# A change to a kernel

A Trainium2 kernel in raw Bass. Each change is traced through the code before it is run; then its result is given, and at the end why.

## The inputs

From the reference program:

~~~python
kernel_name = 'mk_decoder_postln_d1_seqx_r8_2ddfc9'
~~~

The reference program's inputs, by name, type and shape:

~~~text
x: float32 [16, 128, 256]
ctx_2048: float32 [16, 128, 256]
mask_Bx1xSxS_fk0: float32 [16, 1, 128, 128]
L0_attn_Wqkv: float32 [768, 256]
L0_attn_bqkv: float32 [768]
L0_attn_Wo: float32 [256, 256]
L0_attn_bo: float32 [256]
L0_xattn_Wq: float32 [256, 256]
L0_xattn_Wk: float32 [256, 256]
L0_xattn_Wv: float32 [256, 256]
L0_xattn_Wo: float32 [256, 256]
L0_xattn_gate: float32 [1, 32, 1, 1]
L0_ffn_wq: float32 [256, 2048]
L0_ffn_bq: float32 [2048]
L0_ffn_wk: float32 [256, 2048]
L0_ffn_bk: float32 [2048]
L0_ffn_wv: float32 [256, 2048]
L0_ffn_bv: float32 [2048]
L0_ffn_wo: float32 [2048, 256]
L0_ffn_bo: float32 [256]
L0_ffn_ln1_w: float32 [256]
L0_ffn_ln1_b: float32 [256]
L0_ffn_ln2_w: float32 [256]
L0_ffn_ln2_b: float32 [256]
L0_ffn_w_gate: float32 [256, 4]
L0_ffn_we1: float32 [4, 256, 256]
L0_ffn_be1: float32 [4, 256]
L0_ffn_we2: float32 [4, 256, 256]
L0_ffn_be2: float32 [4, 256]
~~~

## The kernel

This version passes the check below. Parts that the changes do not touch are left out, as marked.

~~~python
from contextlib import ExitStack
import numpy as np
import concourse.bass as bass
from concourse import mybir
F32 = mybir.dt.float32
F32R = mybir.dt.float32r
BF16 = mybir.dt.bfloat16
ALU = mybir.AluOpType
ACT = mybir.ActivationFunctionType
AX = mybir.AxisListType
EPS = 1e-5
VIA = {False: lambda t, i: False, True: lambda t, i: False}
FMAX = 3.4028234663852886e38
NB, S, D = 16, 128, 256
PAIRS_Q = [0, 0, 0, 1, 1, 2]
PAIRS_K = [0, 1, 2, 0, 1, 0]
class Lane:
    def __init__(self):
        self.todo, self.cur, self.rest = [], None, 0
    def busy(self):
        return self.cur is not None or len(self.todo) > 0
    def tick(self, force=False):
        self.rest -= 1
        if self.rest > 0 and not force:
            return
        while self.cur is not None or self.todo:
            if self.cur is None:
                self.cur = self.todo.pop(0)()
            r = next(self.cur, 0)
            if r:
                self.rest = r
                return
            self.cur = None
class Prog:
    def __init__(self, nc, ctx):
        self.nc, self.ctx = nc, ctx
        self.q = {e: [] for e in ("pe", "dve", "act", "pool", "sp")}
        self.sems, self.count, self.seen = {}, {}, {}
    def sem(self, name):
        if name not in self.sems:
            self.sems[name] = self.ctx.enter_context(self.nc.semaphore(name))
            self.count[name] = 0
        return self.sems[name]
    def wait(self, eng, toks):
        for t in toks:
            if t is None:
                continue
            name, v = t
            if self.seen.get((eng, name), 0) < v:
                self.seen[(eng, name)] = v
                s = self.sem(name)
                self.q[eng].append(lambda e, s=s, v=v: e.wait_ge(s, v))
    def op(self, eng, fn, waits=(), inc=None, by=1):
        self.wait(eng, waits)
        if inc is None:
            self.q[eng].append(fn)
            return None
        s = self.sem(inc)
        self.count[inc] += by
        self.q[eng].append(lambda e: fn(e).then_inc(s, by))
        return (inc, self.count[inc])
    def dma(self, out, in_, waits, inc, eng="sp"):
        return self.op(eng, lambda e: e.dma_start(out, in_), waits, inc, 16)
    def emit(self):
        with self.nc.Block() as block:
            def run(name):
                def body(e):
                    for f in self.q[name]:
                        f(e)
                return body
            block.sync(run("sp"))
            block.gpsimd(run("pool"))
            block.scalar(run("act"))
            block.vector(run("dve"))
            block.tensor(run("pe"))
def mm3(P, out, lh, ll, rh, rl, waits, start, stop, inc=None, skip=False):
    tok = None
    for n, (a, b) in enumerate(((lh, rh), (lh, rl), (ll, rh))):
        tok = P.op("pe", lambda e, a=a, b=b, n=n: e.matmul(
            out, a, b, start=start and n == 0, stop=stop and n == 2, skip_group_check=skip),
            waits if n == 0 else (), inc if n == 2 else None)
    return tok
def program(nc, I, out, phases=4, nchunks=8):
    ctx = ExitStack()
    P = Prog(nc, ctx)
    def sb(name, shape, dt=F32, st=ctx):
        return st.enter_context(nc.sbuf_tensor(name, shape, dt))
    bank = [ctx.enter_context(nc.psum_tensor(f"bank{k}", [128, 512], F32)) for k in range(8)]
    free = [() for _ in range(8)]
    X = sb("X", [128, NB, D])
# ... lines 91 to 97 left out
    ve = sb("ve", [128, 8])
    rstd = sb("rstd", [128, 8])
    loads = [P.dma(ident[:, :], I["c_ident"], (), "ld_c"),
             P.dma(causal[:, :], I["c_causal"], (), "ld_c"),
             P.dma(causalT[:, :], I["c_causalT"], (), "ld_c")]
    t_c = loads[-1]
    xv = I["x"].rearrange("b p d -> p b d")
    t_x = [P.dma(X[:, 2 * c:2 * c + 2, :], xv[:, 2 * c:2 * c + 2, :], (), f"ld_x{c}") for c in range(8)]
    t_idb = P.op("dve", lambda e: e.tensor_copy(identb[:, :], ident[:, :]), [t_c], "k_dve")
    t_half = P.op("dve", lambda e: e.memset(mhalf[:, :], -0.5), (), "k_dve")
    xdone = {b: (t_x[b // 2],) for b in range(NB)}
    ln_n = [0]
    ln_free = [() for _ in range(8)]
    z_free = [()]
    def layernorm(src, srcw, dst, dstw, name):
        k = ln_n[0] % 8
        ln_n[0] += 1
        t = P.op("dve", lambda e: e.bn_stats(stat[:, k, :], src), [*srcw, *ln_free[k]], "ln_dve")
        t = P.op("dve", lambda e: e.bn_aggr(mv[:, k, :], stat[:, k, :]), [t], "ln_dve")
        t = P.op("dve", lambda e: e.tensor_scalar(ve[:, k:k + 1], mv[:, k, 1:2], EPS, None, ALU.add), [t], "ln_dve")
        t = P.op("pool", lambda e: e.tensor_tensor(rstd[:, k:k + 1], ve[:, k:k + 1], mhalf[:, 0:1], ALU.pow),
                 [t, t_half], "ln_pool")
        def last():
            t2 = P.op("dve", lambda e: e.tensor_scalar(dst, src, mv[:, k, 0:1], rstd[:, k:k + 1],
                                                       ALU.subtract, ALU.mult), [t, *dstw], name)
            ln_free[k] = (t2,)
            return t2
        return last
    st_ab = ExitStack()
    STK = sb("stk", [128, 320, 128], BF16, st_ab)
    VPOOL = sb("vpool", [128, 256, 32], F32, st_ab)
    XTh_ = [sb(f"XTh{i}", [128, 2, 256], F32R, st_ab) for i in range(2)]
    XTl_ = [sb(f"XTl{i}", [128, 2, 256], F32R, st_ab) for i in range(2)]
    ab = sb("ab", [128, 2, 256], F32, st_ab)
    tt = sb("tt", [128, 4, 256], F32, st_ab)
    y = sb("y", [128, 2, 256], F32, st_ab)
    z = sb("z", [128, D], F32, st_ab)
    PB = [sb(f"PB{i}", [128, 3, 2, 256], BF16, st_ab) for i in range(2)]
    PT = [sb(f"PT{i}", [128, 512], F32, st_ab) for i in range(3)]
    R = sb("R", [128, 256], F32, st_ab)
    ON = sb("ON", [128, 256], F32, st_ab)
    OS = sb("OS", [128, 256], F32, st_ab)
    OTh = sb("OTh", [128, 256], F32R, st_ab)
    OTl = sb("OTl", [128, 256], F32R, st_ab)
    sc = {"ab": (), "pb": [(), ()], "npb": 0, "y": (), "tt": (), "bank7": False, "ab_held": False}
    xt_free = [(), ()]
    pt_free = [() for _ in range(3)]
    smallf = {"R": (), "ON": (), "OT": (), "XB": ()}
    ahead_lane, split_lane, end_lane, shift_lane, init_lane = Lane(), Lane(), Lane(), Lane(), Lane()
    lanes = (ahead_lane, split_lane, end_lane, shift_lane, init_lane)
    xnext = {}
    pv_done = {}
    B_STACK = [(i + 3) % 5 for i in range(5)]
    B_VP = [("s", 0, 160), ("a", 0, 192), ("s", 1, 224), ("a", 1, 128), ("s", 2, 96), ("a", 2, 0), ("s", 3, 32), ("a", 3, 64)]
    def drain(which):
        while any(l.busy() for l in which):
            for l in which:
                l.tick(True)
    def small_layer(L, nd, nh, adapter, st):
        nI = nh // 8
        w = 32 // nI
        half = nd // 2
        NQ = 32 if adapter else 16
        KR = 128 if adapter else 99
        KS_ = 128 if adapter else 96
        kinds = ("s", "a") if adapter else ("s",)
        U = (2 if adapter else 1) * 2 * nI
        UU = 2 * nI
        NBUF = 5 if adapter else 10
        NVP = 4 if adapter else 10
        CH = 2
        NCH = nchunks
        nkt = 3 if adapter else 2
        tens = ("q", "k", "a")[:nkt]
        def s_(n, shape, dt=F32):
            return sb(L + "_" + n, shape, dt, st)
        Wh = s_("Wh", [128, 2, 1024], F32R)
        Wl = s_("Wl", [128, 2, 1024], F32R)
        if adapter:
            tabs = s_("tabs", [128, 3, 128])
        else:
            tabs = VPOOL[:, 224:248, :].rearrange("p (t a) b -> p t (a b)", t=6)
        if adapter:
            QS = [STK[:, 64 * j:64 * j + 32, :] for j in B_STACK]
            KS = [STK[:, 64 * j + 32:64 * j + 48, :] for j in B_STACK]
            AS = [STK[:, 64 * j + 48:64 * j + 64, :] for j in B_STACK]
            VP = {k: [None] * NVP for k in kinds}
            for k, i, o in B_VP:
                VP[k][i] = VPOOL[:, o:o + 32, :]
            Wst = [VPOOL[:, 160 + 32 * n:192 + 32 * n, :].rearrange("p a b -> p (a b)") for n in range(2)]
        else:
            QS = [STK[:, 32 * i:32 * i + 16, :] for i in range(NBUF)]
            KS = [STK[:, 32 * i + 16:32 * i + 32, :] for i in range(NBUF)]
            VP = {"s": [VPOOL[:, 16 * i:16 * i + 16, :] for i in range(NVP)]}
            AS = None
# ... lines 193 to 200 left out
        if adapter:
            CX = s_("CX", [128, 2, 256])
            MK = [s_(f"MK{i}", [128, 2, 128]) for i in range(2)]
            MT = [s_(f"MT{i}", [128, 2, 128]) for i in range(2)]
# ... lines 205 to 209 left out
        RW = {k: 3 * nd + (6 if adapter and k == "q" else 0) for k in tens}
        DR = {k: [nc.dram_tensor(f"{L}dr{k}{i}", [2, RW[k] * nh * 128], BF16, kind="Internal").ap()
                  for i in range(2)] for k in tens}
        DS = [nc.dram_tensor(f"{L}ds{i}", [len(kinds), 3 * nh, 128], BF16, kind="Internal").ap() for i in range(2)]
# ... lines 214 to 223 left out
        def split_weights():
            for n in range(2):
                ns = slice(n * 1024, n * 1024 + 1024)
                twh = P.op("act", lambda e, n=n, ns=ns: e.activation(Whf[:, ns], Wst[n], ACT.Copy), [tw], "w_act")
                twl = P.op("dve", lambda e, n=n, ns=ns: e.tensor_tensor(Wlf[:, ns], Wst[n], Whf[:, ns].bitcast(F32), ALU.subtract),
                           [twh], "w_dve")
            wtok[:] = [twh, twl]
            if adapter:
                wtok.append(P.op("act", lambda e: e.activation(tg[:, :], gt[:, :], ACT.Tanh), [tw_g], "w_act"))
# ... lines 233 to 252 left out
        def from_a(bufs):
            out_ = []
            for p in bufs:
                last = [b for b in range(2 * nchunks) if b % 10 == p]
                if last:
                    if ("A", "s", last[-1]) not in pv_done:
                        return None
                    out_.append(pv_done[("A", "s", last[-1])])
            return out_ + [wtok_a[1]]
        def init_stack(i):
            p = 2 * B_STACK[i]
            while from_a((p, p + 1)) is None:
                yield 1
            fr = from_a((p, p + 1))
            ts = [P.op("pool", lambda e, T=T: e.memset(T, 0.0), fr, "z_pool") for T in (QS[i], KS[i], AS[i])]
            yield 1
            for T, r in ((KS, 48), (AS, 51)):
                for g in (0, 64):
                    t_ones[i] = P.dma(T[i][g + r:g + r + 3, :, :], ot[0:3, :], [ts[-1]], f"ld_o{i}")
            for k in tens:
                stack_free[(k, i)] = (ts[-1],)
        def init_vp(k, i, o):
            bufs = (o // 16, o // 16 + 1) if o < 160 else ()
            while from_a(bufs) is None or (o == 224 and ("A", 2 * nchunks - 1) not in xnext):
                yield 1
            more = (*a_last["bo"], *a_last["tabs"]) if o == 224 else ()
            vp_free[(k, i)] = (P.op("pool", lambda e: e.memset(VP[k][i], 0.0), [wtok[1], *more, *from_a(bufs)], "z_pool"),)
            yield 1
# ... lines 281 to 284 left out
        def dr_sem(k, i):
            if not adapter:
                return f"dr_{k}{i}"
            p = 2 * B_STACK[i]
            return {"q": f"dr_q{p}", "k": f"dr_k{p}", "a": f"dr_q{p + 1}"}[k]
        st_ready = {}
        cx_free = [()]
        mk_free = [() for _ in range(2)]
        mask_used = {}
        v_ready, m_ready, mt_ready, c_ready = {}, {}, {}, {}
        def load_small(c):
            i = c % 2
            c_ready[c] = P.dma(CX[:, :, :], I["ctx"].rearrange("b p d -> p b d")[:, 2 * c:2 * c + 2, :],
                               cx_free[0], "ld_cx")
        def load_mask(c):
            i = c % 2
            m_ready[c] = P.dma(MK[i][:, :, :], I["mask"].rearrange("b o p k -> p (b o) k")[:, 2 * c:2 * c + 2, :],
                               mk_free[i], f"ld_mk{i}")
        def pieces(c):
            out_ = []
            i2 = c % 2
            g = 6
            xt, xt_last, t_mk = {}, {}, {}
            def transpose_in(n):
                for b in range(2):
                    src = CX[:, b, :] if n else X[:, 2 * c + b, :]
                    sw = (c_ready[c],) if n else xdone[2 * c + b]
                    for t in range(2):
                        tk = P.op("pe", lambda e, t=t, src=src, b=b: e.transpose(
                            bank[g][:, t * 256 + b * 128:t * 256 + b * 128 + 128], src[:, t * 128:t * 128 + 128], ident[:, :]),
                            [*sw, *free[g], t_c], "xt_pe" if (b, t) == (1, 1) else None)
                if n:
                    cx_free[0] = (tk,)
                    if c + 1 < NCH:
                        load_small(c + 1)
                gh = XTh[n][:, :, :].rearrange("p a b -> p (a b)")
                gl = XTl[n][:, :, :].rearrange("p a b -> p (a b)")
                yield 1
                t1 = P.op("act", lambda e: e.activation(gh, bank[g][:, :], ACT.Copy), [tk, *xt_free[n]], "xt_act")
                yield 1
                t2 = P.op("dve", lambda e: e.tensor_tensor(gl, bank[g][:, :], gh.bitcast(F32), ALU.subtract),
                          [t1, *xt_free[n]], "xt_dve")
                free[g] = (t2,)
                xt[n] = (t1, t2)
                yield 1
            def masks():
                while c >= 2 and c - 2 not in mask_used:
                    yield 1
                for b in range(2):
                    tk = P.op("pe", lambda e, b=b: e.transpose(bank[g][:, b * 128:b * 128 + 128], MK[i2][:, b, :], ident[:, :]),
                              [t_mk[0], *free[g], t_c], "mt_pe" if b else None)
                yield 1
                t1 = P.op("act", lambda e: e.activation(MT[i2][:, :, :].rearrange("p a b -> p (a b)"), bank[g][:, 0:256], ACT.Copy),
                          [tk, *mask_used.get(c - 2, ())], "mt_act")
                free[g] = (t1,)
                mt_ready[c] = (t1, t_mk[0])
            def clamp():
                mkf = MK[i2][:, :, :].rearrange("p a b -> p (a b)")
                t_mk[0] = P.op("dve", lambda e: e.tensor_scalar(mkf, mkf, -FMAX, None, ALU.max), [m_ready[c]], "mk_dve")
                yield 1
            def project(ti):
                k = tens[ti]
                n = 1 if ti == 2 else 0
                col0 = 0 if ti == 0 else 256
                for hf in range(2):
                    for t in range(2):
                        cs = slice(col0 + hf * 128, col0 + hf * 128 + 128)
                        tk = mm3(P, bank[g][:, hf * 256:hf * 256 + 256], Wh[:, t, cs], Wl[:, t, cs],
                                 XTh[n][:, t, :], XTl[n][:, t, :], [*wtok, *xt[n], *free[g]],
                                 t == 0, t == 1, "pj_pe" if (hf, t) == (1, 1) else None)
                    yield 1
                while sc["ab_held"]:
                    yield 1
                sc["ab_held"] = True
                tev = []
                for hf in range(2):
                    if adapter:
                        f = lambda e, hf=hf: e.activation(ab[:, hf, :], bank[g][:, hf * 256:hf * 256 + 256], ACT.Copy,
                                                          scale=1.0 if ti else float(1.0 / np.sqrt(8.0)))
                    else:
                        f = lambda e, hf=hf: e.activation(ab[:, hf, :], bank[g][:, hf * 256:hf * 256 + 256], ACT.Identity,
                                                          bias=bcol[:, 2 * ti + hf:2 * ti + hf + 1])
                    tev.append(P.op("act", f, [tk, *sc["ab"]] + ([] if adapter else [tw_b]), "ab_act"))
                free[g] = (tev[-1],)
                split_lane.todo.append(lambda: split(ti, k, tev[1]))
                yield 2
            def split(ti, k, te):
                pb = sc["npb"] % 2
                sc["npb"] += 1
                if ti == 2:
                    src, e2 = ab, te
                else:
                    src = y
                    v3 = lambda a: a.rearrange("p (b s) -> p b s", b=2)
                    tc = 0 if ti == 0 or adapter else 3
                    v4 = lambda a: a.rearrange("p f (b s) -> p (f b) s", b=2)
                    cosb = tabs[:, tc, :].unsqueeze(1).to_broadcast([128, 4, 128])
                    for hf in range(2):
                        sinb = tabs[:, tc + 1 + hf, :].unsqueeze(1).to_broadcast([128, 2, 128])
                        p1 = P.op("pool", lambda e, hf=hf, sinb=sinb: e.tensor_tensor(
                            v3(tt[:, hf, :]), v3(ab[:, 1 - hf, :]), sinb, ALU.mult), [te, *sc["tt"], tw_t], "rp_pool")
                    d1 = P.op("dve", lambda e: e.tensor_tensor(v4(tt[:, 2:4, :]), v4(ab[:, :, :]), cosb, ALU.mult),
                              [te, *sc["tt"], tw_t], "rp_dve")
                    sc["ab"] = (p1, d1)
                    if not adapter:
                        a_last["tabs"] = (p1, d1)
                    sc["ab_held"] = False
                    e2 = P.op("pool", lambda e: e.tensor_tensor(y[:, :, :], tt[:, 2:4, :], tt[:, 0:2, :], ALU.add),
                              [d1, p1, *sc["y"]], "rp_pool")
                    sc["tt"] = (e2,)
                    yield 2
                h1 = P.op("act", lambda e: e.activation(PB[pb][:, 0, :, :], src[:, :, :], ACT.Copy),
                          [e2, *sc["pb"][pb]], "sp_act")
                h2 = P.op("pool", lambda e: e.tensor_tensor(y[:, :, :], src[:, :, :], PB[pb][:, 0, :, :], ALU.subtract),
                          [h1, *sc["y"]], "sp_pool")
                if ti == 2:
                    sc["ab"] = (h2,)
                    sc["ab_held"] = False
                yield 2
                h3 = P.op("act", lambda e: e.activation(PB[pb][:, 1, :, :], y[:, :, :], ACT.Copy), [h2], "sp_act")
                h4 = P.op("pool", lambda e: e.tensor_tensor(PB[pb][:, 2, :, :], y[:, :, :], PB[pb][:, 1, :, :], ALU.subtract),
                          [h3], "sp_pool")
                sc["y"] = (h4,)
                yield 1
                dr = DR[k][i2]
                wv = dr[:, 0:3 * nd * nh * 128].rearrange("b (a p t) -> b p a t", a=6, p=128)
                for b in range(2):
                    twr = P.dma(wv[b], PB[pb][:, :, :, b * 128:b * 128 + 128].rearrange("p a f t -> p (a f) t"),
                                [h4], f"dw_{k}{i2}")
                sc["pb"][pb] = (twr,)
                yield 2
                rows = dr.rearrange("b (r c) -> b r c", c=nh * 128)
                for b in range(2):
                    i3 = (2 * c + b) % NBUF
                    while (k, i3) not in stack_free:
                        yield 1
                    fr = stack_free.pop((k, i3))
                    T = {"q": QS, "k": KS, "a": AS}[k][i3]
# ... lines 423 to 436 left out
            def values(n, b):
                k = kinds[n]
                bi = (2 * c + b) % NVP
                while (k, bi) not in vp_free:
                    yield 1
                fr = vp_free.pop((k, bi))
                for t in range(2):
                    xs = slice(b * 128, b * 128 + 128)
                    tk = mm3(P, bank[g][:, 0:256], XTh[n][:, t, xs], XTl[n][:, t, xs], Wh[:, t, 512:768], Wl[:, t, 512:768],
                             [*xt[n], *wtok, *free[g]], t == 0, t == 1, "v_pe" if t else None)
                if b:
                    xt_free[n] = (tk,)
                yield 1
                vv = VP[k][bi][:, :, :].rearrange("p (g i) x -> p g i x", i=nI)
                src = bank[g][:, 0:256].rearrange("p (g i x) -> p g i x", i=nI, x=nd)
                for i in range(nI):
                    t1 = P.op("act", lambda e, i=i: e.activation(vv[:, :, i, w * i:w * i + w], src[:, :, i, :], ACT.Copy),
                              [tk, *fr], "v_act")
                free[g] = (t1,)
                v_ready[(k, 2 * c + b)] = t1
                yield 2
            if adapter:
                out_ += [lambda: transpose_in(1)]
            out_ += [lambda: transpose_in(0), lambda: project(0), lambda: project(1)]
            if adapter:
                out_ += [lambda: project(2), clamp, masks]
            for n in range(nkt - 1):
                for b in range(2):
                    out_.append(lambda n=n, b=b: values(n, b))
            return out_
        s_red, pv_last, shift_ready, o_done = {}, {}, {}, {}
        nmf = [(), ()]
        nmT_free = [(), ()]
        nmb_free = [()]
        def unit_of(u):
            b, r = divmod(u, U)
            kd, r = divmod(r, UU)
            t, i = divmod(r, nI)
            return b, kd, t, i, [(nh // 2) * t + nI * j + i for j in range(4)]
        def kst(kd):
            return (KS, AS)[kd] if adapter else KS
        def max_unit(u):
            b, kd, t, i, hs = unit_of(u)
            c, bb = divmod(b, 2)
            i3 = b % NBUF
            ts = slice(0, 128)
            kb = u % 2
            wt = [st_ready[("q", b)], st_ready[("a" if kd else "k", b)], t_ones[i3], *free[kb]]
            for j, h in enumerate(hs):
                tk = P.op("pe", lambda e, j=j, h=h: e.matmul(
                    bank[kb][:, j * 128:j * 128 + 128], QS[i3][0:KS_, h, ts], kst(kd)[i3][0:KS_, h % 16, ts],
                    start=True, stop=True), wt, "s_pe" if j == 3 else None)
            while nmf[b % 2] is None:
                shift_lane.tick(True)
            m = nm[b % 2]
            dst = m[:, kd, t, i, :]
            if kd == 0:
                mk = MK[c % 2][:, bb, :] if adapter else causal[:, :]
                mw = mt_ready[c] if adapter else (t_c,)
                for j in range(4):
                    sl = bank[kb][:, j * 128:j * 128 + 128]
                    tr = P.op("dve", lambda e, j=j, sl=sl: e.tensor_tensor_reduce(
                        out=sl, in0=sl, in1=mk, scale=-1.0, scalar=FMAX, op0=ALU.add, op1=ALU.min,
                        accum_out=dst[:, j:j + 1]), [tk, *mw, *nmf[b % 2]], "m_dve" if j == 3 else None)
            else:
                tr = P.op("dve", lambda e: e.tensor_reduce(dst, bank[kb][:, :].rearrange("p (a b) -> p a b", a=4),
                                                           AX.X, ALU.max, negate=True), [tk, *nmf[b % 2]], "m_dve")
            free[kb] = (tr,)
            if b % 2 == 1 and u % U == UU - 1:
                mk_free[c % 2] = (tr,)
            if u % U == U - 1:
                nmf[b % 2] = None
                shift_lane.todo.append(lambda: shift(b, tr))
        def shift(b, tr):
            c, bb = divmod(b, 2)
            i3 = b % NBUF
            nk = len(kinds)
            W_ = nk * nh
            src = nm[b % 2][:, :, :, :, :]
            t1 = None
            for kd in range(nk):
                for t in range(2):
                    o = t * (nh // 2)
                    t1 = P.op("dve", lambda e, kd=kd, t=t, o=o: e.tensor_copy(
                        nr[:, kd, o:o + nh // 2].rearrange("p (j i) -> p i j", j=4), src[:, kd, t, :, :]),
                        [tr, *nmb_free[0]], "sh_dve")
            nmf[b % 2] = (t1,)
            t2 = P.op("dve", lambda e: e.tensor_copy(nmb[:, :, 0, :], nr[:, :, :]), [t1, *nmb_free[0]], "sh_dve")
            t3 = P.op("dve", lambda e: e.tensor_tensor(nb[:, :, :], nr[:, :, :], nmb[:, :, 0, :], ALU.subtract), [t2], "sh_dve")
            t4 = P.op("dve", lambda e: e.tensor_copy(nmb[:, :, 1, :], nb[:, :, :]), [t3], "sh_dve")
            t5 = P.op("dve", lambda e: e.tensor_tensor(nmb[:, :, 2, :], nb[:, :, :], nmb[:, :, 1, :], ALU.subtract), [t4], "sh_dve")
            yield 2
            while sc["bank7"]:
                yield 1
            sc["bank7"] = True
            g = 7
            gv = bank[g][:, :].bitcast(BF16)
            for kd in range(nk):
                tk = P.op("pe", lambda e, kd=kd: e.transpose(gv[0:3 * nh, kd * 128:kd * 128 + 128],
                                                             nmb[:, kd, :, :].rearrange("p a b -> p (a b)"), identb[:, :]),
                          [t5, t_idb, *free[g]], "sh_pe" if kd == nk - 1 else None)
            nmb_free[0] = (tk,)
            yield 1
            nT = nmT[b % 2]
            ta = P.op("act", lambda e: e.activation(nT[:, :, :].rearrange("p a b -> p (a b)"), gv[0:3 * nh, 0:nk * 128], ACT.Copy),
                      [tk, *nmT_free[b % 2]], "sh_act")
            free[g] = (ta,)
            sc["bank7"] = False
            ds = DS[b % 2]
            td = P.dma(ds.rearrange("k p t -> p k t"), nT[:, :, :], [ta], f"ds{L}{b % 2}")
            nmT_free[b % 2] = (td,)
            yield 1
            dv = ds.rearrange("k (p h) t -> (k p) h t", p=3)
            for hg in range(2 if adapter else 1):
                row = 64 * hg + 48 if adapter else 96
                td = P.dma(QS[i3][row:row + 3 * nk, 16 * hg:16 * hg + 16, :], dv[:, 16 * hg:16 * hg + 16, :], [td],
                           f"dsh{L}{b % 2}")
            shift_ready[b] = td
        def via_pool(t, i):
            return VIA[adapter](t, i)
        def main_unit(u):
            b, kd, t, i, hs = unit_of(u)
            c, bb = divmod(b, 2)
            i3 = b % NBUF
            ts = slice(0, 128)
            kb = 2 + u % 2
            for j, h in enumerate(hs):
                tk = P.op("pe", lambda e, j=j, h=h: e.matmul(
                    bank[kb][:, j * 128:j * 128 + 128], kst(kd)[i3][0:KR, h % 16, ts], QS[i3][0:KR, h, ts],
                    start=True, stop=True), [shift_ready[b], t_ones[i3], *free[kb]], "t_pe" if j == 3 else None)
            pi = u % 3
            if kd == 0:
                mk = (MT[c % 2][:, bb, :] if adapter else causalT[:, :]).unsqueeze(1).to_broadcast([128, 4, 128])
                v4 = lambda a: a.rearrange("p (a b) -> p a b", a=4)
                mw = mt_ready[c] if adapter else (t_c,)
                if via_pool(t, i):
                    tm = P.op("act", lambda e: e.activation(PT[pi][:, :], bank[kb][:, :], ACT.Copy), [tk, *pt_free[pi]], "mt_act")
                    free[kb] = (tm,)
                    tm = P.op("pool", lambda e: e.tensor_tensor(v4(PT[pi][:, :]), v4(PT[pi][:, :]), mk, ALU.add),
                              [tm, *mw], "mt_pool")
                    return pi, tm
                tm = P.op("dve", lambda e: e.tensor_tensor(v4(PT[pi][:, :]), v4(bank[kb][:, :]), mk, ALU.add),
                          [tk, *pt_free[pi], *mw], "mt_dve")
                free[kb] = (tm,)
                te = P.op("act", lambda e: e.activation(PT[pi][:, :], PT[pi][:, :], ACT.Exp), [tm], "e_act")
            else:
                te = P.op("act", lambda e: e.activation(PT[pi][:, :], bank[kb][:, :], ACT.Exp), [tk, *pt_free[pi]], "e_act")
                free[kb] = (te,)
            return te
        def late_exp(pi, tm):
            return P.op("act", lambda e: e.activation(PT[pi][:, :], PT[pi][:, :], ACT.Exp), [tm], "e_act")
        def pv_unit(u, te):
            b, kd, t, i, hs = unit_of(u)
            ob = 4 + (b * len(kinds) + kd) % 2
            k = kinds[kd]
            bi = b % NVP
            first = (t, i) == (0, 0)
            last = (t, i) == (1, nI - 1)
            wt = [te, v_ready[(k, b)], t_one, *free[ob]]
            pi = u % 3
            for den in range(2):
                for j, h in enumerate(hs):
                    lw = ones[:, i, :] if den else VP[k][bi][:, h, :]
                    cs = den * 256 + t * 128
                    tk = P.op("pe", lambda e, j=j, lw=lw, cs=cs, den=den: e.matmul(
                        bank[ob][32 * j:32 * j + 32, cs:cs + 128], lw, PT[pi][:, j * 128:j * 128 + 128],
                        start=first and den == 0, stop=last and den == 1, skip_group_check=True),
                        wt, "pv_pe" if (den, j) == (1, 3) else None)
            pt_free[pi] = (tk,)
# ... lines 606 to 615 left out
        def normalise(b, kd, ob, tk):
# ... lines 617 to 620 left out
                          [tk, *smallf["R"]], "n_dve")
                yield 1
            if adapter and kd:
                for t in range(2):
                    sl = slice(t * 128, t * 128 + 128)
                    t2 = P.op("dve", lambda e, t=t, sl=sl: e.scalar_tensor_tensor(
                        out=ON[:, sl], in0=bank[ob][:, sl], scalar=tg[:, t:t + 1], in1=R[:, sl],
                        op0=ALU.mult, op1=ALU.mult), [t1, wtok[2], *smallf["ON"]], "n_dve")
            else:
                t2 = P.op("dve", lambda e: e.tensor_tensor(dst[:, :], bank[ob][:, 0:256], R[:, :], ALU.mult),
                          [t1, *smallf["ON"], *smallf["XB"]], "n_dve")
            free[ob] = (t2,)
            smallf["R"] = (t2,)
            if adapter and kd == 0:
                yield 1
                return
            if adapter:
                t2 = P.op("pool", lambda e: e.tensor_tensor(ON[:, :], ON[:, :], OS[:, :], ALU.add), [t2], "n_pool")
                yield 1
                t3 = P.op("act", lambda e: e.activation(OTh[:, :], ON[:, :], ACT.Copy), [t2, *smallf["OT"]], "n_act")
                t4 = P.op("pool", lambda e: e.tensor_tensor(OTl[:, :], ON[:, :], OTh[:, :].bitcast(F32), ALU.subtract),
                          [t3, *smallf["OT"]], "n_pool")
            else:
                for t in range(2):
                    sl = slice(t * 128, t * 128 + 128)
                    t3 = P.op("act", lambda e, t=t, sl=sl: e.activation(OTh[:, sl], ON[:, sl], ACT.Identity,
                                                                        bias=bcol[:, 4 + t:5 + t]),
                              [t2, *smallf["OT"]], "n_act")
                for t in range(2):
                    sl = slice(t * 128, t * 128 + 128)
                    t4 = P.op("dve", lambda e, t=t, sl=sl: e.scalar_tensor_tensor(
                        out=OTl[:, sl], in0=ON[:, sl], scalar=bcol[:, 4 + t:5 + t], in1=OTh[:, sl].bitcast(F32),
                        op0=ALU.add, op1=ALU.subtract), [t3, *smallf["OT"]], "n_dve")
            smallf["ON"] = (t3, t4)
            if adapter:
                resid = X[:, b, :]
                rw = xdone[b]
            else:
                resid = OS[:, :]
                rw = (P.op("pool", lambda e: e.tensor_tensor(OS[:, :], X[:, b, :], bo, ALU.add),
                           [*xdone[b], tw_bo, *smallf["XB"]], "xb_pool"),)
                a_last["bo"] = rw
            yield 3 if adapter else 5
            toks = (t3, t4)
            while sc["bank7"]:
                yield 1
            sc["bank7"] = True
            g = 7
            for t in range(2):
                sl = slice(t * 128, t * 128 + 128)
                tk = mm3(P, bank[g][:, 0:256], OTh[:, sl], OTl[:, sl], Wh[:, t, 768:1024], Wl[:, t, 768:1024],
                         [*toks, *free[g]], t == 0, t == 1, "wo_pe" if t else None)
            smallf["OT"] = (tk,)
            yield 1
            tz_ = P.op("dve", lambda e: e.tensor_tensor(z[:, :], bank[g][:, 0:256], resid, ALU.add),
                       [tk, *rw, *z_free[0]], "z_dve")
            free[g] = (tz_,)
            sc["bank7"] = False
            smallf["XB"] = (tz_,)
            fin = layernorm(z[:, :], (tz_,), X[:, b, :], (), "ln_dve")
            yield 1
            tx = fin()
            z_free[0] = (tx,)
            xdone[b] = (tx,)
            xnext[(L, b)] = True
            if adapter:
                saved[b] = P.dma(x2d[b], X[:, b, :], [tx], f"sv{b // 4}")
        NU = NCH * 2 * U
        LAG = U + (10 if adapter else 8)
        ahead = 1 if adapter else 2
        if adapter:
            load_small(0)
            for c in range(min(2, NCH)):
                load_mask(c)
        else:
            for c in range(min(ahead, NCH)):
                ahead_lane.todo += pieces(c)
            drain(lanes)
        delay = 6 if adapter else 0
        pend = {}
        def force():
            for l in lanes:
                l.tick(True)
        def step(s):
            r = s % (2 * U)
            if s < NU and r == delay and s // (2 * U) + ahead < NCH:
                ahead_lane.todo += pieces(s // (2 * U) + ahead)
            if s < NU:
                b, kd = s // U, s % U // UU
                while ("q", b) not in st_ready or ("ak"[kd == 0], b) not in st_ready or (adapter and b // 2 not in mt_ready):
                    force()
                max_unit(s)
            shift_lane.tick()
            end_lane.tick()
            ahead_lane.tick()
            split_lane.tick()
            v = s - LAG
            if 0 <= v < NU:
                while v // U not in shift_ready:
                    shift_lane.tick(True)
                    end_lane.tick(True)
                pend[v] = main_unit(v)
            if isinstance(pend.get(v - 1, ("",))[0], int):
                pend[v - 1] = late_exp(*pend[v - 1])
            end_lane.tick()
            ahead_lane.tick()
            split_lane.tick()
            if 0 <= v - 2 < NU:
                b, kd = (v - 2) // U, (v - 2) % U // UU
                while (kinds[kd], b) not in v_ready or free[4 + (b * len(kinds) + kd) % 2] is None:
                    force()
                pv_unit(v - 2, pend.pop(v - 2))
            shift_lane.tick()
# ... lines 734 to 739 left out
            if adapter and s < NU:
                if r == 0 and 2 <= c < NCH:
                    load_mask(c)
        return dict(step=step, n=NU, steps=NU + LAG + 3, pieces=pieces, split_weights=split_weights, wtok=wtok,
                    init=init_q if adapter else None)
    x2d = nc.dram_tensor("x2", [NB, 128, 256], F32, kind="Internal").ap()
    saved = {}
    layer_free, wtok_a, a_last = [], [], {}
    LA = small_layer("A", 16, 16, False, st_ab)
    wtok_a.extend(LA["wtok"])
    LB = small_layer("B", 8, 32, True, st_ab) if phases >= 2 else None
# ... lines 751 to 792 left out
    def norm(b):
        fins[b] = layernorm(src[:, c * n + b, :], xdone[c * n + b], XN[:, b, :], xn_free[b], "xn_dve")
    def norm2(b):
        tn[b] = fins[b]()
# ... lines 797 to 820 left out
def big_attention(P, nc, I, st, st2, sb, bank, free, X, xdone, ident, causal, t_c, layernorm, layer_free, x2d, saved, nb):
    L = "C"
    enter = tuple(layer_free)
    def s_(n, shape, dt=F32):
        return sb(L + "_" + n, shape, dt, st)
    def k_(n, shape, dt=F32):
        return sb(L + "_" + n, shape, dt, st2)
    W = 2048
    Wh = [k_(f"Wh{i}", [128, W], F32R) for i in range(2)]
    Wl = [k_(f"Wl{i}", [128, W], F32R) for i in range(2)]
    XN = k_("XN", [128, 4, 256])
    XF = k_("XF", [128, 2, 512])
# ... lines 833 to 843 left out
    QK = [s_(f"QK{i}", [128, 2, 512]) for i in range(3)]
    V = [s_(f"V{i}", [128, 4, 256]) for i in range(2)]
    Pt = [s_(f"P{i}", [128, 512]) for i in range(2)]
    PT = s_("PT", [128, 512])
# ... lines 848 to 861 left out
    def load_half(src, n, dst, sem, waits):
        return P.dma(dst, src[:, n * 1024:n * 1024 + 1024], waits, sem)
    def split_half(i, n, src, waits):
        ns = slice(n * 1024, n * 1024 + 1024)
        a = P.op("act", lambda e: e.activation(Wh[i][:, ns], src, ACT.Copy), waits, "w_act")
        b = P.op("dve", lambda e: e.tensor_tensor(Wl[i][:, ns], src, Wh[i][:, ns].bitcast(F32), ALU.subtract), [a], "w_dve")
        wt.setdefault(i, ())
        wt[i] += (a, b)
        return b
    gs = [0]
    def gb():
        gs[0] ^= 1
        g = 6 + gs[0]
        def fr(t=None):
            if t is None:
                return free[g]
            free[g] = (t,)
        return g, fr
# ... lines 880 to 892 left out
    def prepare(c):
        return normed_transposed(P, L, c, 4, X, xdone, wcol, t_w, XN, xn_free, XF, XTh[0], XTl[0],
                                 lambda: (*xt_free[0], *xf_free[0]), bank, gb, ident, t_c, layernorm)
# ... lines 896 to 937 left out
    def scores(u):
        qi, kb, qk = u % 2, u % 2, u % 3
        for b in range(4):
            bs = slice(b * 128, b * 128 + 128)
            tk = P.op("pe", lambda e, bs=bs: e.matmul(bank[kb][:, bs], QK[qk][:, 0, bs], QK[qk][:, 1, bs],
                                                      start=True, stop=True),
                      [ready[(u, 0)], ready[(u, 1)], *free[kb]], "s_pe" if b == 3 else None)
        qk_free[qk] = (tk,)
        for b in range(4):
            sl = bank[kb][:, b * 128:b * 128 + 128]
            tr = P.op("dve", lambda e, b=b, sl=sl: e.tensor_tensor_reduce(
                out=sl, in0=sl, in1=causal[:, :], scale=-1.0, scalar=FMAX, op0=ALU.add, op1=ALU.min,
                accum_out=nm[qi][:, b:b + 1]), [tk, *nmf[qi]], "m_dve" if b == 3 else None)
        return tr
    def exps(u, tr):
        qi = kb = u % 2
        for b in range(4):
            bs = slice(b * 128, b * 128 + 128)
            te = P.op("act", lambda e, b=b, bs=bs: e.activation(Pt[qi][:, bs], bank[kb][:, bs], ACT.Exp, scale=-1.0,
                                                                bias=nm[qi][:, b:b + 1], accum_out=sm[qi][:, b:b + 1]),
                      [tr, *p_free[qi], *smf[qi]], "e_act" if b == 3 else None)
        free[kb] = (te,)
        nmf[qi] = (te,)
        return te
    def soft(u, te):
        qi = u % 2
        td = P.op("dve", lambda e: e.reciprocal(rc[qi][:, :], sm[qi][:, :]), [te, *smf[qi]], "r_dve")
        tp = P.op("pool", lambda e: e.tensor_tensor(
            Pt[qi][:, :].rearrange("p (a b) -> p a b", a=4), Pt[qi][:, :].rearrange("p (a b) -> p a b", a=4),
            rc[qi][:, :].unsqueeze(2).to_broadcast([128, 4, 128]), ALU.mult), [td], "r_pool")
        smf[qi] = (tp,)
        return tp
    def turn(u, tp):
        qi = u % 2
        for b in range(4):
            bs = slice(b * 128, b * 128 + 128)
            tk = P.op("pe", lambda e, bs=bs: e.transpose(bank[2][:, bs], Pt[qi][:, bs], ident[:, :]),
                      [tp, t_c, *free[2]], "t_pe" if b == 3 else None)
        p_free[qi] = (tk,)
        ta = P.op("act", lambda e: e.activation(PT[:, :], bank[2][:, :], ACT.Copy), [tk, *pt_free[0]], "pt_act")
        free[2] = (ta,)
        return ta
    def pv(u, c, ta):
        hp, hh = divmod(u % 16, 2)
        h = 2 * hp + hh
        for b in range(4):
            bs = slice(b * 128, b * 128 + 128)
            tk = P.op("pe", lambda e, b=b, bs=bs: e.matmul(bank[3][:, bs], V[hp % 2][:, b, hh * 128:hh * 128 + 128],
                                                           PT[:, bs], start=True, stop=True),
                      [ta, ready[("v", c, hp, 0)], ready[("v", c, hp, 1)], *free[3]], "pv_pe" if b == 3 else None)
        pt_free[0] = (tk,)
# ... lines 989 to 997 left out
    def outp(u, toks):
        hp, hh = divmod(u % 16, 2)
        cs = slice(1536 + hh * 256, 1536 + hh * 256 + 256)
        for b in range(4):
            yb = 4 + b // 2
            bs = slice(b * 128, b * 128 + 128)
            for n, (x_, w_) in enumerate(((OTh, Wh), (OTh, Wl), (OTl, Wh))):
                tk = P.op("pe", lambda e, b=b, n=n, x_=x_, w_=w_, yb=yb, bs=bs: e.matmul(
                    bank[yb][:, (b % 2) * 256:(b % 2) * 256 + 256], x_[:, bs], w_[hp][:, cs],
                    start=(u % 16 == 0 and b % 2 == 0 and n == 0), stop=(u % 16 == 15 and b % 2 == 1 and n == 2),
                    skip_group_check=True), [*toks, *wt[hp], *free[yb]], "y_pe" if (b, n) == (3, 2) else None)
        ot_free[0] = (tk,)
        return tk
    def residual(c, tk):
        for b in range(4):
            yb = 4 + b // 2
            bi = 4 * c + b
            t1 = P.op("dve", lambda e, b=b, yb=yb, bi=bi: e.tensor_tensor(
                X[:, bi, :], bank[yb][:, (b % 2) * 256:(b % 2) * 256 + 256], X[:, bi, :], ALU.add),
                [tk, *xdone[bi], saved[bi]], "x_dve")
            free[yb] = (t1,)
            t2 = P.op("pool", lambda e, bi=bi: e.tensor_tensor(X[:, bi, :], X[:, bi, :], bo[:, :], ALU.add),
                      [t1, t_bo], "x_pool")
            xdone[bi] = (t2,)
# ... lines 1022 to 1031 left out
    NU = 16 * nch
    te, tp, ta, to, w_last = {}, {}, {}, {}, {}
# ... lines 1034 to 1042 left out
    for u in range(NU + 3):
# ... lines 1044 to 1074 left out
        if c + 1 < nch:
# ... lines 1076 to 1079 left out
            if r == 13:
                xt_free[0] = (tlast,)
                while steps:
                    steps.pop(0)()
        elif c + 1 == nch:
# ... lines 1085 to 1102 left out
            if r == 13:
                xt_free[0] = (tlast,)
                while dsteps:
                    dsteps.pop(0)()
    layer_free.clear()
    layer_free.extend([tk, *xdone[nb - 1], *[t for k in range(8) for t in free[k]]])
    return dict(Wh=Wh[:2], Wl=Wl[:2], XN=XN, XF=XF, XTh=XTh[0], XTl=XTl[0], wcol=wcol2, t_w=t_w2, xt=dxt, wt=(*wt[0], *wt[1]))
def experts(P, nc, I, st, sb, bank, free, X, xdone, ident, causal, t_c, layernorm, layer_free, x2d, saved, nb, ov, kept):
    L = "D"
    enter = tuple(layer_free)
    def s_(n, shape, dt=F32):
        return sb(L + "_" + n, shape, dt, st)
# ... lines 1115 to 1119 left out
    XN = kept["XN"]
    XF = [kept["XF"], s_("XF1", [128, 2, 512])]
    XTh = [kept["XTh"], s_("XTh1", [128, 2, 512], F32R)]
    XTl = [kept["XTl"], s_("XTl1", [128, 2, 512], F32R)]
    G = [s_(f"G{i}", [128, 512]) for i in range(2)]
    HH = [s_(f"HH{i}", [128, 8, 512], F32R) for i in range(2)]
    HL = [s_(f"HL{i}", [128, 8, 512], F32R) for i in range(2)]
# ... lines 1127 to 1147 left out
    def gb():
        gs[0] = (gs[0] + 1) % 4
        g = 4 + gs[0]
        def fr(t=None):
            if t is None:
                return free[g]
            free[g] = (t,)
        return g, fr
# ... lines 1156 to 1164 left out
    def load_x2(c):
        x2t[c] = P.dma(X2[c % 2][:, :, :], x2d[4 * c:4 * c + 4].rearrange("b p d -> p b d"),
                       [*[saved[4 * c + b] for b in range(4)], *x2_free[c % 2]], f"ld_x2{c % 2}")
    def prepare(c):
        return normed_transposed(P, L, c, 4, X, xdone, wcol, t_w, XN, xn_free, XF[c % 2], XTh[c % 2], XTl[c % 2],
                                 lambda: xt_free[c % 2], bank, gb, ident, t_c, layernorm)
    def gate(c, xt):
# ... lines 1172 to 1178 left out
        D_ = lambda fn, w: P.op("dve", fn, w, "g_dve")
# ... lines 1180 to 1210 left out
        e_, it = divmod(m, 2)
# ... lines 1212 to 1224 left out
    def combine(c, b, hd, tcomb):
# ... lines 1226 to 1229 left out
        for e_ in range(4):
            kb = e_
            for it in range(2):
                m = e_ * 2 + it
                cs = slice(m * 256, m * 256 + 256)
                tk = mm3(P, bank[kb][:, 0:256], HH[i][:, m, bs], HL[i][:, m, bs], W2h[:, cs], W2l[:, cs],
                         [*hd[m], *wt, *free[kb]], it == 0, it == 1, "o_pe" if it else None)
            t1 = P.op("dve", lambda e, e_=e_, kb=kb: e.tensor_tensor(tb[e_ % 2][:, :], bank[kb][:, 0:256], b2[:, e_, :], ALU.add),
                      [tk, t_b2, *yf[yi]] + ([] if e_ < 2 else [tprev[e_ % 2]]), "o_dve")
            free[kb] = (t1,)
            in1 = X2[i][:, b, :] if e_ == 0 else y[yi][:, :]
            t2 = P.op("dve", lambda e, e_=e_, in1=in1: e.scalar_tensor_tensor(
# ... lines 1242 to 1247 left out
        def last():
            t = fin()
            yf[yi] = (t,)
            P.dma(ov[:, bi, :], X[:, bi, :], [t], "st_o")
# ... lines 1252 to 1288 left out
def tables():
# ... lines 1290 to 1295 left out
    def tab(theta, pos, nh, scale):
        ang = (pos[None, :] * theta[:, None]).astype(f)
        ang = np.repeat(ang, nh, axis=0)
        co, si = np.cos(ang), np.sin(ang)
        sc = f(scale)
        return np.stack([co * sc, -si * sc, si * sc, co, -si, si], axis=1).astype(f)
    bf = mybir.dt.np(BF16)
    c["c_zero"] = np.zeros((6, 4096), bf)
# ... lines 1304 to 1311 left out
    si[64:] *= -1
    sc = f(1.0 / np.sqrt(128.0))
    c["Ctabs"] = np.stack([co * sc, si * sc, co, si], axis=1).astype(f)
    return c
def rows_ktile(w):
    return np.ascontiguousarray(w.reshape(2, 128, -1).transpose(1, 0, 2).reshape(128, -1))
def halves(nd, nh):
    return np.array([h * nd + f * (nd // 2) + d for f in range(2) for d in range(nd // 2) for h in range(nh)])
def layouts(a):
    f = {}
    pA, pB = halves(16, 16), halves(8, 32)
    W = np.asarray(a["L0_attn_Wqkv"]).T
# ... lines 1324 to 1354 left out
def kernel(**inputs):
    import concourse.bacc as bacc
    from concourse.bass_utils import run_bass_kernel_spmd as run
    nc = bacc.Bacc("TRN2", target_bir_lowering=False, num_devices=1)
    arrays = {**tables(), **layouts(inputs)}
    I = {k: nc.dram_tensor("in_" + k, v.shape, mybir.dt.from_np(v.dtype), kind="ExternalInput").ap()
         for k, v in arrays.items()}
    out = nc.dram_tensor("out_0", (NB, S, D), F32, kind="ExternalOutput").ap()
    program(nc, I, out)
    r = run(nc, [{"in_" + k: v for k, v in arrays.items()}], core_ids=[0])
    return r.results[0]["out_0"]
~~~

## The check

Each version is built for the chip and then run in the instruction-level simulator with its race detector on. The run must end, and the outputs must be finite and agree with the reference within bounds. A version can fail by a data race, a semaphore race, a deadlock, NaN or inf, wrong values, a read of memory that it has not written, or a refusal by the build. The simulator fills memory that was never written with NaN and refuses most reads of bytes that still belong to an earlier tile. The race detector takes semaphore waits and drains, with what follows from them, as order. Queue order serves between TensorE's matmuls and transposes, except in the row-tile case below; on another engine it does not order a compute instruction's write after an earlier compute instruction's read, whatever the distance. It also counts as data races, when nothing orders them, two engines on one PSUM bank and 32-partition quadrant, reads included; two matmuls from different row tiles of one tiling mode into one bank and quadrant; and two Pool instructions in which different Q7 cores both read or both write the same 16 partitions, the cores being counted from each operand's start partition. A wait on an engine's compute instruction covers its earlier compute instructions. Most reads of SBUF or PSUM bytes last written under another tensor's name are refused, padding included.

## Change 1, to the kernel above

~~~diff
--- before.py
+++ after.py
@@ -9,6 +9,7 @@
 ACT = mybir.ActivationFunctionType
 AX = mybir.AxisListType
 EPS = 1e-5
+M1, M2 = 2, 2
 VIA = {False: lambda t, i: False, True: lambda t, i: False}
 FMAX = 3.4028234663852886e38
 NB, S, D = 16, 128, 256
@@ -139,7 +140,7 @@
     OS = sb("OS", [128, 256], F32, st_ab)
     OTh = sb("OTh", [128, 256], F32R, st_ab)
     OTl = sb("OTl", [128, 256], F32R, st_ab)
-    sc = {"ab": (), "pb": [(), ()], "npb": 0, "y": (), "tt": (), "bank7": False, "ab_held": False}
+    sc = {"ab": (), "pb": [(), ()], "npb": 0, "y": (), "tt": (), "max_bank": 1, "ab_held": False}
     xt_free = [(), ()]
     pt_free = [() for _ in range(3)]
     smallf = {"R": (), "ON": (), "OT": (), "XB": ()}
@@ -326,7 +327,7 @@
                           [t1, *xt_free[n]], "xt_dve")
                 free[g] = (t2,)
                 xt[n] = (t1, t2)
-                yield 1
+                yield M2
             def masks():
                 while c >= 2 and c - 2 not in mask_used:
                     yield 1
@@ -338,6 +339,7 @@
                           [tk, *mask_used.get(c - 2, ())], "mt_act")
                 free[g] = (t1,)
                 mt_ready[c] = (t1, t_mk[0])
+                yield M1
             def clamp():
                 mkf = MK[i2][:, :, :].rearrange("p a b -> p (a b)")
                 t_mk[0] = P.op("dve", lambda e: e.tensor_scalar(mkf, mkf, -FMAX, None, ALU.max), [m_ready[c]], "mk_dve")
@@ -481,6 +483,7 @@
             i3 = b % NBUF
             ts = slice(0, 128)
             kb = u % 2
+            sc["max_bank"] = kb
             wt = [st_ready[("q", b)], st_ready[("a" if kd else "k", b)], t_ones[i3], *free[kb]]
             for j, h in enumerate(hs):
                 tk = P.op("pe", lambda e, j=j, h=h: e.matmul(
@@ -526,22 +529,17 @@
             t4 = P.op("dve", lambda e: e.tensor_copy(nmb[:, :, 1, :], nb[:, :, :]), [t3], "sh_dve")
             t5 = P.op("dve", lambda e: e.tensor_tensor(nmb[:, :, 2, :], nb[:, :, :], nmb[:, :, 1, :], ALU.subtract), [t4], "sh_dve")
             yield 2
-            while sc["bank7"]:
-                yield 1
-            sc["bank7"] = True
-            g = 7
+            g = sc["max_bank"] ^ 1
             gv = bank[g][:, :].bitcast(BF16)
             for kd in range(nk):
                 tk = P.op("pe", lambda e, kd=kd: e.transpose(gv[0:3 * nh, kd * 128:kd * 128 + 128],
                                                              nmb[:, kd, :, :].rearrange("p a b -> p (a b)"), identb[:, :]),
                           [t5, t_idb, *free[g]], "sh_pe" if kd == nk - 1 else None)
             nmb_free[0] = (tk,)
-            yield 1
             nT = nmT[b % 2]
             ta = P.op("act", lambda e: e.activation(nT[:, :, :].rearrange("p a b -> p (a b)"), gv[0:3 * nh, 0:nk * 128], ACT.Copy),
                       [tk, *nmT_free[b % 2]], "sh_act")
             free[g] = (ta,)
-            sc["bank7"] = False
             ds = DS[b % 2]
             td = P.dma(ds.rearrange("k p t -> p k t"), nT[:, :, :], [ta], f"ds{L}{b % 2}")
             nmT_free[b % 2] = (td,)
@@ -550,7 +548,7 @@
             for hg in range(2 if adapter else 1):
                 row = 64 * hg + 48 if adapter else 96
                 td = P.dma(QS[i3][row:row + 3 * nk, 16 * hg:16 * hg + 16, :], dv[:, 16 * hg:16 * hg + 16, :], [td],
-                           f"dsh{L}{b % 2}")
+                           f"dsh{L}{b % (2 if adapter else 4)}")
             shift_ready[b] = td
         def via_pool(t, i):
             return VIA[adapter](t, i)
@@ -662,9 +660,6 @@
                 a_last["bo"] = rw
             yield 3 if adapter else 5
             toks = (t3, t4)
-            while sc["bank7"]:
-                yield 1
-            sc["bank7"] = True
             g = 7
             for t in range(2):
                 sl = slice(t * 128, t * 128 + 128)
@@ -675,7 +670,6 @@
             tz_ = P.op("dve", lambda e: e.tensor_tensor(z[:, :], bank[g][:, 0:256], resid, ALU.add),
                        [tk, *rw, *z_free[0]], "z_dve")
             free[g] = (tz_,)
-            sc["bank7"] = False
             smallf["XB"] = (tz_,)
             fin = layernorm(z[:, :], (tz_,), X[:, b, :], (), "ln_dve")
             yield 1
~~~

### Trace

**Step 1. Hunks in order.**
- `M1, M2 = 2, 2`: two Python constants for lane pacing.
- `sc`: key `"bank7"` goes and `"max_bank": 1` comes.
- `transpose_in`: its last `yield 1` becomes `yield M2` (bank 6, pacing only).
- `masks`: a `yield M1` after `mt_ready[c]`.
- `max_unit`: `sc["max_bank"] = kb` before the matmuls into bank 0 or 1.
- `shift`: the bank 7 flag loop goes, `g = sc["max_bank"] ^ 1`, and the `yield 1` between transposes and ACT copy goes. Touches banks 0/1, `nmT`, `DS[b % 2]`, semaphores `sh_pe`, `sh_act`, `ds{L}{b % 2}`.
- `dsh` semaphore: `b % 2` becomes `b % 4` for layer A.
- `normalise`: the bank 7 flag is dropped in three places.

**Step 2. Pacing.** `yield M2` follows `free[g] = (t2,)` and `xt[n] = (t1, t2)`. `yield M1` follows `free[g] = (t1,)`. Both come after the bookkeeping, so any user of bank 6 in between takes a complete token. `Lane.tick` just counts `rest` down longer. Closed.

**Step 3. Is bank 7 safe without its flag?** The printed users of bank 7 in these layers were `shift` and the end part of `normalise`. `shift` has left. `normalise` writes bank 7, yields once, then issues `tz_` and sets `free[g] = (tz_,)`. During that yield `free[7]` is stale, so a second user would be harmful. A lane runs one generator at a time (`self.cur`); the line that appends `normalise` is left out, but the name `end_lane` and its ticks fit. No printed line reads `sc["bank7"]` any more.

**Step 4. Can the transposes in bank 0/1 meet a max unit?** Within `max_unit`, `free[kb]` is stale between the matmuls and `free[kb] = (tr,)`. The loop `while nmf[b % 2] is None: shift_lane.tick(True)` can run `shift` at that point, but then `max_bank` is `kb` and `g` is the other bank, whose `free` holds the previous unit's `tr`. `shift` issues the transposes with `*free[g]`, then `ta`, then `free[g] = (ta,)` with no yield. The next unit in that bank waits on `ta`. PE overwrites after the DVE read, and ACT reads after `sh_pe`. `start=True` clears written bits only in a bank with no open group, because each score matmul is `start` and `stop`. Closed for banks.

**Step 5. Legality in the new bank.** `gv = bank[g].bitcast(BF16)` is `[128, 1024]`; layer A writes `gv[0:48, 0:128]`, layer B `gv[0:96, 0:256]`. The Trainium skill's PSUM page says a 2-byte PE transpose writes two slots as one word; counts of 128 with unit step keep each pair aligned. The name is still that of the bank, and ACT reads exactly the columns and rows just written.

**Step 6. When is `shift(b)` issued relative to `main_unit`, layer A?** nI = 2, U = 4, LAG = U + 8 = 12. `max_unit(4b+3)` appends `shift(b)`. In step 4b+3 the first shift tick issues the DVE part and sets `rest` = 2; the tick at the step's end makes it 1. In step 4b+4 the tick before `main_unit` makes it 0 and resumes.
- Old code at that tick: the transposes only, then `yield 1`; the ACT copy and the `ds` DMA came on the later tick, after `main_unit(4b+4-12)`.
- New code at that tick: transposes, `ta` and the `ds` DMA, all before `main_unit(4(b-2))`, the first unit of batch b-2.
An additional shift tick in lines 734 to 739 would only bring this earlier.

**Step 7. What went with the removed yield?** The old `ta` stood on the ACT queue behind the `te` of unit 4(b-2). That `te` waits on `mt_dve`, which waits on `t_pe`, whose matmuls wait on `shift_ready[b-2]`. So old `ds(b)` followed completion of the `dsh(b-2)` DMA. In the new order that chain stands behind `ta`, on PE as well as on ACT.

**Step 8. Does anything use that order?** `DS` has two slots. `dsh(b-2)` reads `DS[b % 2]` in `P.dma(QS[i3][row:...], dv[...], [td], ...)`; `ds(b)` writes the same DRAM bytes in `P.dma(ds.rearrange(...), nT, [ta], ...)`. Take b = 2: step 4's later tick issues `dsh(0)`; step 12 issues `ds(2)`, then `main_unit(0)`, the first instruction that waits on `shift_ready[0]`.
Candidate orders for `ds(2)` after `dsh(0)`:
- `ta` waits `tk` and `nmT_free[0]`, which is `ds(0)`, the DMA before `dsh(0)`, not it.
- `tk` waits `t5`, `t_idb` and `free[g]`: DVE work of max units and `shift(2)`; `max_unit` waits `st_ready`, `t_ones`, `free`, none from `dsh`.
- `nmb_free` is the transposes of `shift(1)`; no `main_unit` has been issued before step 12.
- Both DMAs are issued by SP. The DMA page says two DMAs on one queue are not ordered across the 16 engines, and the completion semaphore is the order available. No printed SP entry waits on `dshA0` in between.
So, as far as these candidates go, nothing printed orders this read with this write. The gap in time is several steps, but time is not an order for the detector. The same holds of these candidates for b = 3 (main of batch 1 at step 16), a middle b = 8 (step 36, main of batch 6), and b = 15 (step 64, main of batch 13). Lines 423 to 436 belong to stack loads of other batches and are not guessed at.

**Step 9. The `dsh` semaphore.** With `% 4`, `dsh(b+4)` shares with `dsh(b)`. Its `ta` is issued at step 4b+20, after `main_unit(4b)` at 4b+12, and its transposes stand behind that wait on PE. Thus increments do not mix. The split cures the semaphore sharing, while `DS` keeps two slots and `nmT_free` does not cover the readers of `DS`.

**Step 10. Layer B.** U = 16, LAG = 26. `shift(b+2)` transposes at 16b+48, `main_unit` of b at 16b+26, so PE has already waited on `shift_ready[b]`. `DS` and `dshB` stay ordered there.

**Step 11. Weighing.** Banks, bits, semaphores and lane pacing close. What stays open is the DRAM scratch `AdS0`/`AdS1` use in layer A (named `Ads0` and `Ads1` in the code), where `ds(b)` overwrites bytes that `dsh(b-2)` reads with no wait between, from b = 2 on and on every schedule. Values probably still agree, since the gap is long. The forecast is a data race in DRAM; the remaining doubt is an ordering wait in unseen lines.

Verdict before the run: it fails with a data race (chance of passing: 17 in 100).

### Result

The version passed the check.

## Why change 1 passed

A near version failed with a semaphore race:

~~~text
SemaphoreRace: SP (I-171) increments semaphore 156:dshA0 from 16 to 32 and is not ordered after PE (I-10972)'s wait for it >= 16, which can be met by SP (I-143) (incremented it to 16) and also by this update: on hardware the wait may pass after either.
~~~

From that version to this one:

~~~diff
--- before.py
+++ after.py
@@ -549,5 +549,5 @@
                 row = 64 * hg + 48 if adapter else 96
                 td = P.dma(QS[i3][row:row + 3 * nk, 16 * hg:16 * hg + 16, :], dv[:, 16 * hg:16 * hg + 16, :], [td],
-                           f"dsh{L}{b % 2}")
+                           f"dsh{L}{b % (2 if adapter else 4)}")
             shift_ready[b] = td
         def via_pool(t, i):
@@ -681,5 +681,5 @@
                 saved[b] = P.dma(x2d[b], X[:, b, :], [tx], f"sv{b // 4}")
         NU = NCH * 2 * U
-        LAG = U + (8 if adapter else 8)
+        LAG = U + (10 if adapter else 8)
         ahead = 1 if adapter else 2
         if adapter:
~~~

The weakest place is the `dsh` semaphore in layer A. With `g = sc["max_bank"] ^ 1` and the later `yield 1` removed, `shift(2)` issues its transposes, `ta` and `ds` at step 12 before `main_unit(0)`, the first PE wait on `shift_ready[0]`. `U` is 4 and `LAG` is 12. Formerly `ta` came a tick later, behind that unit's `te` on ACT, so `dsh(2)` followed PE's wait.

The near version kept `b % 2`; its other difference, the `LAG` of layer B (24 there, 26 here), leaves layer A's 12 alone. Its message shows SP I-171 raising `dshA0` from 16 to 32 with no order after PE I-10972's wait for 16, which I-143 was meant to meet. In layer A each `dsh(b)` is one DMA that raises its semaphore by 16, so these are `dsh(2)` and `dsh(0)`. The deciding rule comes from the message: an increment that could also meet an older wait must be ordered after that wait, or after the increments that the wait counted; here it was ordered after neither.

With `b % (2 if adapter else 4)`, `dshA0` is next raised by `dsh(4)`. Its transposes enter PE at step 20, behind `main_unit(0)` at step 12, and `ta`, `ds` and `dsh` follow by semaphores. Layer B keeps two: its transposes for b+2 come at 16b+48, and `main_unit` for b starts at 16b+26.

The passing run reports no race on `DS`. The trace did not find what orders that reuse.

The trace in hindsight. Step 8 stopped short and step 11 went wrong. "nothing printed orders this read with this write" speaks only of the candidates listed there, and step 11 raised it to "on every schedule", which the passing run does not bear out. It did not follow the other SP traffic between step 4 and step 12. The stack load that follows from about step 6 has to wait for that write, presumably on SP, the default of `P.dma`, and so before `ds(2)`. Within one ring, that is one queue of one DMA engine, a later packet's write comes after an earlier packet's read, so this is the likely order as far as the DMAs share rings; across engines nothing is ordered, and the load's own lines are left out.

The DMA page says that a later descriptor's completion does not prove an earlier one's writes complete, though within one queue of one SDMA engine it does prove its reads done. The simulator pass alone does not settle the `DS` reuse on a chip; not run there. The kernel before the change had the old `te` chain there.

Steps 6, 7, 9 and 10 hold: step 9 found the real hazard and its cure.

To carry over. When a removed yield moves a DMA ahead of the consumer's wait, check whether its semaphore increment can meet that older wait, and count the steps until the same semaphore name returns. Before calling a scratch reuse unordered under this check, follow the other waits on the issuing queue between the two DMAs.
